# A change to a kernel

A Trainium2 kernel in Tile for eight cores. Each change is traced through the code before it is run; then its result is given, and at the end why.

## The inputs

From the reference program:

~~~python
kernel_name = 'mk_adj_preln_d2_adj_r2_e70964'
_drawn_inputs = setup_float32
def setup_float32(seed: int=0):
    np.random.seed(seed)
    _w = jnp.asarray
    def _rec_inputs():
        import jax
        import jax.numpy as jnp
        _gk = jax.random.key(0)
        x = -0.0005207 + 1.001 * jax.random.normal(jax.random.fold_in(_gk, 1), (4096, 128), jnp.float32)
        _a = jax.random.bernoulli(jax.random.fold_in(_gk, 2), 0.00195312, (4096, 4096))
        _a = jnp.logical_or(_a, jnp.swapaxes(_a, -1, -2))
        _a = jnp.logical_or(_a, jnp.eye(4096, dtype=bool))
        _af = _a.astype(jnp.float32)
        _af = _af * jax.random.uniform(jax.random.fold_in(_gk, 3), (4096, 4096), jnp.float32, 0.05, 2.05)
        adj = _af
        return (x, adj)
    x, adj = _rec_inputs()
    def _L0_gnn_setup():
        import jax, jax.numpy as jnp
        import numpy as np
        N = 4096
        D = 128
        CUTOFF = 1.0
        MU = 1.0
        SIGMA = 0.5
        def sensitivity(r, mu, sigma):
            return jnp.exp(-(1.0 / r - 1.0 / mu) ** 2 / (2.0 * sigma * sigma))
        key = jax.random.key(0)
        k_z, k_d, k_w = jax.random.split(key, 3)
        z = jax.random.normal(k_z, (N, D), dtype=jnp.float32)
        dist_matrix = jax.random.uniform(k_d, (N, N), dtype=jnp.float32) * 2.0 + 0.05
        W = jax.random.normal(k_w, (D, D), dtype=jnp.float32)
        B = jnp.zeros((D,), dtype=jnp.float32)
        return {'z': z, 'dist_matrix': dist_matrix, 'W': W, 'B': B}
    _L0_gnn_all = _L0_gnn_setup()
    _L0_gnn_in = {k: v for k, v in _L0_gnn_all.items() if k in ('W', 'B')}
    del _L0_gnn_all
    def _L1_gnn_setup():
        import jax, jax.numpy as jnp
        import numpy as np
        N = 4096
        D_IN = 128
        D_OUT = 128
        key = jax.random.key(0)
        k1, k2, k3 = jax.random.split(key, 3)
        x = jax.random.normal(k1, (N, D_IN), dtype=jnp.float32)
        adj = jax.random.uniform(k2, (N, N), dtype=jnp.float32)
        W = jax.random.normal(k3, (D_OUT, D_IN), dtype=jnp.float32) * (1.0 / np.sqrt(D_IN))
        return {'x': x, 'adj': adj, 'W': W}
    _L1_gnn_all = _L1_gnn_setup()
    _L1_gnn_in = {k: v for k, v in _L1_gnn_all.items() if k in ('W',)}
    del _L1_gnn_all
    return {'x': x, 'adj': adj, 'L0_gnn_W': _L0_gnn_in['W'], 'L0_gnn_B': _L0_gnn_in['B'], 'L1_gnn_W': _L1_gnn_in['W']}
def setup_float32(seed=0):
    import zlib
    import numpy as np
    out = dict(_drawn_inputs(seed))
    spreads = {'L0_gnn_B': (0.0, 0.435)}
    factors = {}
    for name, (base, spread) in spreads.items():
        noise = np.random.default_rng([zlib.crc32(name.encode()), seed]).standard_normal(out[name].shape)
        drawn = base * np.exp(spread * noise) if base else spread * noise
        out[name] = jnp.asarray(drawn.astype(out[name].dtype))
    for name, factor in factors.items():
        out[name] = (out[name] * factor).astype(out[name].dtype)
    return out
def setup_inputs():
    return {k: jnp.asarray(v).astype(jnp.bfloat16) for k, v in setup_float32(0).items()}
~~~

## The kernel

This version passes the check below.

~~~python
import math
from contextlib import ExitStack
import concourse.bass as bass
from concourse import mybir
from concourse.libnrt import get_dma_mask_from_physical, logical_to_physical_core_id
BF = mybir.dt.bfloat16
F16 = mybir.dt.float16
F32 = mybir.dt.float32
I16 = mybir.dt.int16
U16 = mybir.dt.uint16
AF = mybir.ActivationFunctionType
OP = mybir.AluOpType
ET = mybir.EngineType
ALL = [list(range(8))]
CH = 4
NCH = 8
W = CH * 512
EPS = 1e-5
GSCALE = math.sqrt(math.pi) / 2.0
ONE = 0x3F80
LOW = 0x3E00
PIECES = ((0, 1), (2, 3))
EARLY = (1, 1, 1)
PAIRS = (0, 1)
ORDER = """
    heat:T heat:T d0:V heat:T heat:T a0:V heat:T stats:V heat:T p0:G heat:T d1:V deg1:T rs:A a1:V
    heat:T ln0:A hn:V heat:T p1:G deg2:T ex0:A d2:V a2:V deg0:T hT:A ia01:G p2:V ln1:A hm:T d3:V
    deg3:T ia00:V ex1:A a3:V heat:T q2:G sq0:A d4:V deg4:T ia11_0:G ia10_0:V a4:V heat:T heat:T p3:V
    ln2:A p4:G eg0:A d5:V deg5:T a5:V heat:T q3:V heat:T p5:G q4:V ex2:A d6:V deg6:T msg:A a6:V
    ln3:A heat:T ln4:A heat:T p6:V q5:G ex3:A deg7:T d7:V ex4:A q6:V ip3_0:G ln5:A a7:V heat:T ln6:A
    heat:T p7:V rdy:G ex5:A heat:T heat:T ex6:A q7:V heat:T ip2_0:V ln7:A ip6_1:G ia31_0:V arrive:D
    heat:T dsb:V ex7:A heat:T ia30_0:V ip6_0:G dct:T ia20_0:V ia11_1:V ia21_0:V g1_0:A ia61_0:G
    ia60_0:V ip5_1:V ip4_0:V ip7_0:V g23_0:A ip4_1:G m1_0:T ia40_0:V ia71_0:V m0:T ia70_0:V ia41_0:G
    ip5_0:V ia10_1:V g67_0:A ip2_1:V m23_0:T ia50_0:G ia51_0:V ip3_1:V ia41_1:V heat:T ia61_1:V
    ia21_1:G dcc:V g45_0:A ip7_1:V m67_0:T ia20_1:V diag:G ia60_1:V ia31_1:V heat:T ia51_1:V
    ia30_1:V ia71_1:G g1_1:A m45_0:T ia50_1:V xT:V g23_1:A dinv:G heat:T xa:V ia70_1:V xm:T heat:T
    ia40_1:G xb:V heat:T g67_1:A vm:T m1_1:T xt:V xp:G m23_1:T xz:V g45_1:A m67_1:T o:T m45_1:T
"""
def input_shard_spec():
    rows = ("core_a", "core_b", "hbm")
    return {"x": (rows, None), "adj": (rows, None)}
def kernel(tc, ins, outs):
    nc = tc.nc
    x, adj, w0, b0, w1 = (ins[k] for k in ("x", "adj", "L0_gnn_W", "L0_gnn_B", "L1_gnn_W"))
    out = outs[0]
    V, S, G, T = nc.vector, nc.scalar, nc.gpsimd, nc.tensor
    with (
        tc.sbuf_pool(name="sb", bufs=1) as sb,
        tc.sbuf_pool(name="wk", bufs=2) as wk,
        tc.psum_pool(name="pa", bufs=1) as pa,
        tc.psum_pool(name="pm", bufs=2) as pm,
        tc.psum_pool(name="pl", bufs=1) as pl,
        tc.manual_schedule(engines={ET.Activation, ET.DVE, ET.PE, ET.Pool, ET.SP}),
        ExitStack() as stack,
    ):
        msg_all = sb.tile([128, 8, 4, 128], BF, name="msg_all")
        z_all = [sb.tile([128, 8, 128], BF, name=f"z_all{b}") for b in range(4)]
        o_all = [sb.tile([128, 8, len(g), 128], BF, name=f"o_all{q}") for q, g in enumerate(PIECES)]
        shared = [msg_all[:]] + [z[:] for z in z_all] + [o[:] for o in o_all]
        xn = sb.tile([128, 4, 128], BF, name="xn")
        at_all = sb.tile([128, NCH * W + 512], BF, name="at_all")
        at = [at_all[:, c * W:(c + 1) * W].rearrange("p (k i) -> p k i", k=CH) for c in range(NCH)]
        w0s = sb.tile([128, 128], BF, name="w0s")
        w1s = sb.tile([128, 128], BF, name="w1s")
        b0s = sb.tile([1, 128], BF, name="b0s")
        S.dma_start(out=xn[:], in_=x[:, :].rearrange("(b p) d -> p b d", p=128))
        S.preload_act_table_set("natural_log_exp_and_others")
        flips = []
        for c in range(NCH):
            flips.append(nc.sync.dma_start_transpose(out=at[c], in_=adj[:, c * 512:(c + 1) * 512]))
            if c == 4:
                nc.sync.dma_start(out=w0s[:], in_=w0[:, :])
                nc.sync.dma_start(out=b0s[:], in_=b0[:].rearrange("(o d) -> o d", o=1))
        nc.sync.dma_start(out=w1s[:], in_=w1[:, :])
        pid = G.partition_id()
        ident = sb.tile([128, 128], BF, name="ident")
        G.memset(ident[:], 1.0)
        G.affine_select(out=ident[:], in_=ident[:], compare_op=OP.is_equal, fill=0.0, base=0, pattern=[[-1, 128]], channel_multiplier=1)
        ident32 = sb.tile([128, 128], F32, name="ident32")
        G.tensor_copy(ident32[:], ident[:])
        cmat = sb.tile([128, 128], BF, name="cmat")
        V.memset(cmat[:], 0.0)
        ones = sb.tile([128, 128], BF, name="ones")
        V.memset(ones[:], 1.0)
        mean_bf = sb.tile([128, 1], BF, name="mean_bf")
        V.memset(mean_bf[:], 1.0 / 128)
        mean_f = sb.tile([128, 1], F32, name="mean_f")
        V.memset(mean_f[:], 1.0 / 128)
        bias = sb.tile([128, 4], F32, name="bias")
        V.memset(bias[:, 0:1], -math.sqrt(2.0))
        V.memset(bias[:, 1:2], -1.0)
        V.memset(bias[:, 2:3], -math.log(GSCALE))
        V.memset(bias[:, 3:4], -2.0 - math.log(GSCALE))
        half = sb.tile([128, 4], F32, name="half")
        V.memset(half[:], -0.5)
        st = sb.tile([128, 4, 6], F32, name="st")
        mv = sb.tile([128, 4, 2], F32, name="mv")
        rs = sb.tile([128, 4], F32, name="rs")
        hn = sb.tile([128, 4, 128], BF, name="hn")
        hT = sb.tile([128, 4, 128], BF, name="hT")
        msg = sb.tile([128, 4, 128], BF, name="msg")
        xT = sb.tile([128, 512], BF, name="xT")
        w1T = sb.tile([128, 128], BF, name="w1T")
        dsb = sb.tile([128, 512], F32, name="dsb")
        dc = sb.tile([128, 8], F32, name="dc")
        dinv = sb.tile([128, 4], F32, name="dinv")
        deg_ps = pa.tile([128, 512], F32, name="deg_ps", tag="deg")
        agg_ps = [pa.tile([128, 256], F32, name=f"agg_ps{h}", tag=f"agg{h}") for h in range(2)]
        p1s, p2s, lns, vs, ips = ({} for _ in range(5))
        aa = sb.tile([128, NCH, CH, 512], BF, name="aa")
        hps, mps, dcp = [], [], []
        link = {}
        heat = pl.tile([128, 512], F32, name="heat", tag="l2")
        def warm(n):
            for _ in range(n):
                T.matmul(heat[:], lhsT=ident[:], rhs=ident[:, None, :].broadcast_to([128, 4, 128]), start=True, stop=True)
        def evac(E, out, in_, relu=False):
            if E is S:
                S.activation(out=out, in_=in_, func=AF.Relu) if relu else S.copy(out, in_)
            elif relu:
                V.tensor_scalar(out=out, in0=in_, scalar1=0.0, scalar2=None, op0=OP.max)
            else:
                V.tensor_copy(out, in_)
        def exchange(dst, src, k, how):
            cc, sems = link["cc"], link["sems"]
            cc.remote_dma_broadcast_einops(dst[:], src, remote_sem=sems[k], repeat=how)
            cc.wait_inc(sems[k], 16, acquire=[dst[:]])
        warm(8)
        xps = []
        def t_stats(E):
            xps.append(pl.tile([128, 4, 128], BF, name="xps", tag="l0"))
            for b in range(4):
                T.transpose(xps[0][:, b, :], xn[:, b, :], ident[:])
            warm(2)
            for b in range(4):
                V.bn_stats(out=st[:, b, :], in_=xn[:, b, :])
            for b in range(4):
                V.bn_aggr(out=mv[:, b, :], in_=st[:, b, :])
            V.tensor_scalar(out=rs[:], in0=mv[:, :, 1], scalar1=EPS, scalar2=None, op0=OP.add)
        def t_rs(E):
            S.activation(out=rs[:], in_=rs[:], func=AF.Ln)
            S.activation(out=rs[:], in_=rs[:], func=AF.Exp, scale=-0.5)
        def t_hn(E):
            for b in range(4):
                V.tensor_scalar(out=hn[:, b, :], in0=xn[:, b, :], scalar1=mv[:, b, 0:1], scalar2=rs[:, b:b + 1], op0=OP.subtract, op1=OP.mult)
            V.tensor_scalar(out=cmat[:], in0=ident[:], scalar1=-1.0 / 128, scalar2=None, op0=OP.add)
            hps.append(pm.tile([128, 4, 128], BF, name="hps", tag="m"))
            for b in range(4):
                T.transpose(hps[0][:, b, :], hn[:, b, :], ident[:])
        def t_hT(E):
            evac(E, hT[:], hps[0][:], relu=True)
        def t_msg(E):
            evac(E, msg[:], mps[0][:])
        def t_xT(E):
            evac(E, xT[:], xps[0][:].rearrange("p b d -> p (b d)"))
        def t_rdy(E):
            cc = link["cc"] = stack.enter_context(tc.collective(replica_groups=ALL, shared_outs=shared, sems=9))
            link["sems"] = cc.sems
            for sig in cc.barrier_signals:
                for f in flips:
                    tc.add_manual_dep(sig, f.ins.name, mybir.DependencyInfo(mybir.DependencyClass.Sync, mybir.DependencyReason.DATA), reason="transposes first")
            exchange(msg_all, msg[:], 0, "R p b d -> S p R b d")
        def own(b):
            return slice(256 * (b // 2) + b % 2, 256 * (b // 2) + 256, 2)
        wpp = []
        def t_dsb(E):
            V.tensor_scalar(out=dsb[:], in0=deg_ps[:], scalar1=1.0, scalar2=None, op0=OP.add)
        def t_dct(E):
            wpp.append(pl.tile([128, 128], BF, name="wps", tag="l1"))
            T.transpose(wpp[0][:], w1s[:], ident[:])
            dcp.append(pm.tile([128, 8], F32, name="dc_ps", tag="m"))
            dc_ps = dcp[0]
            for b in range(4):
                T.matmul(dc_ps[:, b:b + 1], lhsT=dsb[:, b * 128:(b + 1) * 128], rhs=mean_f[:], start=True, stop=True)
            for b in range(4):
                T.matmul(dc_ps[:, 4 + b:5 + b], lhsT=dsb[:, own(b)], rhs=mean_f[:], start=True, stop=True)
        def t_dcc(E):
            V.tensor_copy(w1T[:], wpp[0][:])
            V.tensor_copy(dc[:], dcp[0][:])
        def t_hm(E):
            mps.append(pm.tile([128, 4, 128], F32, name="mps", tag="m"))
            for b in range(4):
                T.matmul(mps[0][:, b, :], lhsT=hT[:, b, :], rhs=w0s[:], start=True, stop=False)
                T.matmul(mps[0][:, b, :], lhsT=ones[0:1, :], rhs=b0s[:], start=False, stop=True)
        def t_d(E, c):
            d = aa[:, c]
            if E is S:
                S.activation(out=d.bitcast(I16), in_=at[c].bitcast(I16), func=AF.Copy, bias=-float(ONE))
            else:
                V.tensor_scalar(out=d.bitcast(I16), in0=at[c].bitcast(I16), scalar1=-ONE, scalar2=None, op0=OP.add)
        tally = []
        def t_deg(E, c):
            for k in range(CH):
                tally.append(k)
                T.matmul(deg_ps[:], lhsT=ones[:], rhs=at[c][:, k, :], start=len(tally) == 1, stop=len(tally) == CH * NCH)
        def t_a(E, c):
            a = aa[:, c]
            V.tensor_scalar(out=a.bitcast(U16), in0=a.bitcast(U16), scalar1=0x10000 + LOW - ONE, scalar2=ONE - 0x10000, op0=OP.max, op1=OP.add)
        def t_p(E, c):
            p1 = p1s[c] = wk.tile([128, 2, 512], F16, name="p1", bufs=8)
            E.tensor_tensor(out=p1[:], in0=aa[:, c, 0:2, :], in1=aa[:, c, 2:4, :], op=OP.mult)
        def t_q(E, c):
            p2 = p2s[c] = wk.tile([128, 512], F16, name="p2", bufs=8)
            E.tensor_tensor(out=p2[:], in0=p1s[c][:, 0, :], in1=p1s[c][:, 1, :], op=OP.mult)
        def t_ln(E, c):
            if c in PAIRS:
                ln = lns[c] = wk.tile([128, 2, 512], F32, name="lnp", bufs=1)
                S.activation(out=ln[:], in_=p1s[c][:], func=AF.Ln)
            else:
                ln = lns[c] = wk.tile([128, 512], F32, name="ln", bufs=2)
                S.activation(out=ln[:], in_=p2s[c][:], func=AF.Ln)
        def t_ex(E, c):
            if c in PAIRS:
                v = ips[c] = wk.tile([128, 2, 512], F16, name="ip", bufs=8)
            else:
                v = vs[c] = wk.tile([128, 512], F16, name="v", bufs=8)
            S.activation(out=v[:], in_=lns[c][:], func=AF.Exp, scale=-1.0)
        def cols(h):
            return slice(0, 512) if h is None else slice(256 * h, 256 * h + 256)
        def size(h):
            return 512 if h is None else 256
        def t_ip(E, c, h=None):
            if c not in ips:
                ips[c] = wk.tile([128, 2, 512], F16, name="ip", bufs=8)
            i = cols(h)
            E.tensor_tensor(out=ips[c][:, :, i], in0=vs[c][:, None, i].broadcast_to([128, 2, size(h)]), in1=p1s[c][:, :, i], op=OP.mult)
        def t_ia(E, c, t, h=None):
            i = cols(h)
            a = aa[:, c, (t if c in PAIRS else 1 - t)::2, i]
            E.tensor_tensor(out=a.bitcast(F16), in0=ips[c][:, t, None, i].broadcast_to([128, 2, size(h)]), in1=a, op=OP.mult)
        def t_g(E, cs, h=None):
            g = aa[:, cs[0]:cs[-1] + 1:max(1, cs[-1] - cs[0]), :, cols(h)]
            S.activation(out=g, in_=g.bitcast(F16), func=AF.Derivative_Erf, scale=math.sqrt(2.0), bias=bias[:, 0:1])
        def t_sq(E, c):
            u = aa[:, c].bitcast(F16)
            if E is S:
                S.activation(out=u, in_=u, func=AF.Square, bias=bias[:, 1:2])
            else:
                V.tensor_scalar(out=u, in0=u, scalar1=-1.0, scalar2=None, op0=OP.add)
                V.tensor_tensor(out=u, in0=u, in1=u, op=OP.mult)
        def t_eg(E, c):
            S.activation(out=aa[:, c], in_=aa[:, c].bitcast(F16), func=AF.Exp, scale=-2.0, bias=bias[:, 2:3])
        count = [0, 0]
        def gather(cs, h):
            for e in (0, 1) if h is None else (h,):
                for c in cs:
                    for k in range(CH):
                        count[e] += 1
                        T.matmul(agg_ps[e][:], lhsT=msg_all[:, c, (k + 2) % CH, :], rhs=aa[:, c, k, cols(e)], start=count[e] == 1, stop=count[e] == CH * NCH)
        x1b = sb.tile([128, 512], BF, name="x1b")
        xcb = sb.tile([128, 256], BF, name="xcb")
        sq1 = sb.tile([128, 512], BF, name="sq1")
        h1 = sb.tile([128, 512], BF, name="h1")
        tt = [sb.tile([128, 2], F32, name=f"t{q}") for q in range(2)]
        ss = [sb.tile([128, 2], F32, name=f"s{q}") for q in range(2)]
        z = [sb.tile([128, 128], BF, name=f"z{b}") for b in range(4)]
        xc = {}
        def chain_a(q):
            i = cols(q)
            V.scalar_tensor_tensor(out=x1b[:, i], in0=agg_ps[q][:], scalar=GSCALE, in1=xT[:, i], op0=OP.mult, op1=OP.add)
        def chain_m(q):
            i = cols(q)
            for j in range(1 + q):
                xc[q, j] = pm.tile([128, 256], F32, name=f"xc{q}{j}", tag="m")
                T.matmul(xc[q, j][:], lhsT=cmat[:], rhs=x1b[:, i], start=True, stop=True)
        def chain_b(q):
            i = cols(q)
            if q == 0:
                V.tensor_copy(xcb[:], xc[0, 0][:])
                V.tensor_tensor(out=sq1[:, i], in0=xcb[:], in1=xcb[:], op=OP.mult)
                V.tensor_scalar(out=h1[:, i], in0=xcb[:], scalar1=0.0, scalar2=None, op0=OP.max)
            else:
                S.activation(out=sq1[:, i], in_=xc[1, 0][:], func=AF.Square)
                V.tensor_scalar(out=h1[:, i], in0=xc[1, 1][:], scalar1=0.0, scalar2=None, op0=OP.max)
        zps, vps = {}, {}
        def chain_v(q, between=lambda: None):
            var_ps = vps[q] = pm.tile([128, 2], F32, name=f"var{q}", tag="m")
            z_ps = zps[q] = pm.tile([128, 2, 128], F32, name=f"zp{q}", tag="m")
            for b in range(2):
                T.matmul(var_ps[:, b:b + 1], lhsT=sq1[:, 256 * q + 128 * b:256 * q + 128 * b + 128], rhs=mean_bf[:], start=True, stop=True)
            between()
            for b in range(2):
                T.matmul(z_ps[:, b, :], lhsT=h1[:, 256 * q + 128 * b:256 * q + 128 * b + 128], rhs=w1T[:], start=True, stop=True)
        def chain_c(q):
            V.scalar_tensor_tensor(out=tt[q][:], in0=vps[q][:], scalar=EPS, in1=dc[:, 2 * q:2 * q + 2], op0=OP.add, op1=OP.mult)
        def chain_d(q):
            if q == 0:
                G.tensor_tensor(out=ss[q][:], in0=tt[q][:], in1=half[:, 0:2], op=OP.pow)
            else:
                S.activation(out=tt[q][:], in_=tt[q][:], func=AF.Ln)
                S.activation(out=ss[q][:], in_=tt[q][:], func=AF.Exp, scale=-0.5)
        def chain_e(q):
            for j in range(2):
                b = 2 * q + j
                V.tensor_scalar(out=z[b][:], in0=zps[q][:, j, :], scalar1=ss[q][:, j:j + 1], scalar2=None, op0=OP.mult)
                exchange(z_all[b], z[b][:], 1 + b, "R p d -> S p R d")
        x1n = []
        def residual(q):
            if q == 0:
                x1n.append(pa.tile([128, 4, 128], BF, name="x1n", tag="deg"))
            for b in (2 * q, 2 * q + 1):
                T.transpose(x1n[0][:, b, :], x1b[:, own(b)], ident[:])
        def t_diag(E):
            diag = at_all[:, bass.ds(pid * W, W + 512)].rearrange("p (k i) -> p k i", k=CH)[:, :, 0:128]
            G.tensor_tensor(out=diag, in0=diag, in1=ident[:, None, :].broadcast_to([128, CH, 128]), op=OP.add)
        def t_dinv(E):
            G.tensor_tensor(out=dinv[:], in0=dc[:, 4:8], in1=half[:], op=OP.pow)
        o_ps = []
        blocks = [(k, b) for k in (0, 1) for b in range(4)] + [(k, b) for g in ((0, 1), (2, 3)) for k in (2, 3) for b in g]
        def spread(n):
            if not o_ps:
                o_ps.extend(pl.tile([128, 128], F32, name=f"o_ps{b}", tag=f"l{b}") for b in range(3))
                o_ps.append(pa.tile([128, 128], F32, name="o_ps3", tag="agg0"))
            for _ in range(n):
                k, b = blocks.pop(0)
                for c in range(8):
                    T.matmul(o_ps[b][:], lhsT=at[c][:, k, own(b)], rhs=z_all[k][:, c, :], start=(k == 0 and c == 0), stop=(k == 3 and c == 7))
        plain = {
            "stats": t_stats, "rs": t_rs, "hn": t_hn, "hT": t_hT, "msg": t_msg, "xT": t_xT, "rdy": t_rdy,
            "dsb": t_dsb, "dcc": t_dcc, "diag": t_diag, "dinv": t_dinv,
            "dct": t_dct, "hm": t_hm, "arrive": lambda E: None,
            "xm": lambda E: chain_m(0), "vm": lambda E: chain_v(0), "xa": lambda E: chain_a(0), "xb": lambda E: chain_b(0), "xt": lambda E: chain_c(0),
            "xp": lambda E: chain_d(0), "xz": lambda E: (chain_e(0), residual(0)),
        }
        chunked = {"d": t_d, "deg": t_deg, "a": t_a, "p": t_p, "q": t_q, "ln": t_ln, "ex": t_ex, "sq": t_sq, "eg": t_eg}
        for word in ORDER.split():
            name, eng = word.split(":")
            E = {"V": V, "A": S, "G": G, "T": T, "D": None}[eng]
            body, _, tail = name.partition("_")
            kind = body.rstrip("0123456789")
            num = [int(ch) for ch in body[len(kind):]]
            h = int(tail) if tail else None
            if kind == "heat":
                warm(1)
            elif kind == "o":
                spread(1)
            elif kind == "m":
                gather(num, h)
            elif kind in plain:
                plain[kind](E)
            elif kind == "ia":
                t_ia(E, *num, h)
            elif kind == "ip":
                t_ip(E, *num, h)
            elif kind == "g":
                t_g(E, num, h)
            else:
                chunked[kind](E, *num)
        S.preload_act_table_set("natural_log_exp_and_others")
        chain_a(1)
        spread(EARLY[0])
        chain_m(1)
        chain_b(1)
        spread(EARLY[1])
        chain_v(1, lambda: spread(EARLY[2]))
        chain_c(1)
        chain_d(1)
        chain_e(1)
        spread(len(blocks) - 8)
        residual(1)
        spread(8)
        where = {b: (q, j) for q, g in enumerate(PIECES) for j, b in enumerate(g)}
        for b in range(4):
            rl = wk.tile([128, 128], F32, name="rl")
            S.activation(out=rl[:], in_=o_ps[b][:], func=AF.Relu, scale=dinv[:, b:b + 1])
            q, j = where[b]
            V.tensor_tensor(out=o_all[q][:, 0, j], in0=rl[:], in1=x1n[0][:, b, :], op=OP.add)
        orow = out[:, :].rearrange("(r g p b) d -> g p r b d", r=8, g=2, b=2)
        cc, sems = link["cc"], link["sems"]
        for arm in tc.SwitchCoreId([ET.Pool, ET.SP], n=256):
            base = arm.logical - arm.logical % 8
            phys = [logical_to_physical_core_id(base + r, arm.node_id_4) for r in range(8)]
            me = arm.logical % 8
            for k in range(4) if me else ():
                q, j = where[k]
                slot = 5 + 2 * q + me // 4
                cc.remote_dma(
                    o_all[q][:, me, j],
                    o_all[q][:, 0, j],
                    remote_sem=sems[slot],
                    pid=phys[0] % 8,
                    routing_id=arm.pa.rid,
                    dma_engine_mask=get_dma_mask_from_physical(phys[me], phys[0]),
                )
            if me == 0:
                count = [get_dma_mask_from_physical(p, phys[0]).bit_count() for p in phys]
                for q in range(2):
                    for k, ranks in enumerate((slice(0, 4), slice(4, 8))):
                        cc.wait_inc(sems[5 + 2 * q + k], 2 * sum(count[max(1, 4 * k):4 * k + 4]), acquire=[o_all[q][:, ranks]])
                        nc.sync.dma_start(out=orow[q][:, ranks], in_=o_all[q][:, ranks])
~~~

## The check

Each version is built for the chip and then run in the instruction-level simulator with its race detector on. The run must end, and the outputs must be finite and agree with the reference within bounds. A version can fail by a data race, a semaphore race, a deadlock, NaN or inf, wrong values, a read of memory that it has not written, or a refusal by the build. The simulator fills memory that was never written with NaN and refuses most reads of bytes that still belong to an earlier tile. Tile gives a tile its slot at its first write; tiles of one tag take their slots in the order in which the code first writes them, while other ready work may be reordered; a deadlock over slots is found when the kernel is built. The race detector takes semaphore waits and drains, with what follows from them, as order. Queue order serves between TensorE's matmuls and transposes, except in the row-tile case below; on another engine it does not order a compute instruction's write after an earlier compute instruction's read, whatever the distance. It also counts as data races, when nothing orders them, two engines on one PSUM bank and 32-partition quadrant, reads included; two matmuls from different row tiles of one tiling mode into one bank and quadrant; and two Pool instructions in which different Q7 cores both read or both write the same 16 partitions, the cores being counted from each operand's start partition. A wait on an engine's compute instruction covers its earlier compute instructions. Most reads of SBUF or PSUM bytes last written under another tensor's name are refused, padding included.

## Change 1, to the kernel above

~~~diff
--- before.py
+++ after.py
@@ -23,18 +23,19 @@
 EARLY = (1, 1, 1)
 PAIRS = (0, 1)
 ORDER = """
-    heat:T heat:T d0:V heat:T heat:T a0:V heat:T stats:V heat:T p0:G heat:T d1:V deg1:T rs:A a1:V
-    heat:T ln0:A hn:V heat:T p1:G deg2:T ex0:A d2:V a2:V deg0:T hT:A ia01:G p2:V ln1:A hm:T d3:V
-    deg3:T ia00:V ex1:A a3:V heat:T q2:G sq0:A d4:V deg4:T ia11_0:G ia10_0:V a4:V heat:T heat:T p3:V
-    ln2:A p4:G eg0:A d5:V deg5:T a5:V heat:T q3:V heat:T p5:G q4:V ex2:A d6:V deg6:T msg:A a6:V
-    ln3:A heat:T ln4:A heat:T p6:V q5:G ex3:A deg7:T d7:V ex4:A q6:V ip3_0:G ln5:A a7:V heat:T ln6:A
-    heat:T p7:V rdy:G ex5:A heat:T heat:T ex6:A q7:V heat:T ip2_0:V ln7:A ip6_1:G ia31_0:V arrive:D
-    heat:T dsb:V ex7:A heat:T ia30_0:V ip6_0:G dct:T ia20_0:V ia11_1:V ia21_0:V g1_0:A ia61_0:G
-    ia60_0:V ip5_1:V ip4_0:V ip7_0:V g23_0:A ip4_1:G m1_0:T ia40_0:V ia71_0:V m0:T ia70_0:V ia41_0:G
-    ip5_0:V ia10_1:V g67_0:A ip2_1:V m23_0:T ia50_0:G ia51_0:V ip3_1:V ia41_1:V heat:T ia61_1:V
-    ia21_1:G dcc:V g45_0:A ip7_1:V m67_0:T ia20_1:V diag:G ia60_1:V ia31_1:V heat:T ia51_1:V
-    ia30_1:V ia71_1:G g1_1:A m45_0:T ia50_1:V xT:V g23_1:A dinv:G heat:T xa:V ia70_1:V xm:T heat:T
-    ia40_1:G xb:V heat:T g67_1:A vm:T m1_1:T xt:V xp:G m23_1:T xz:V g45_1:A m67_1:T o:T m45_1:T
+    heat:T heat:T d0:V heat:T heat:T a0:V heat:T stats:V heat:T p0:G heat:T deg1:T d1:V rs:A a1:V
+    heat:T ln0:A hn:V heat:T p1:G heat:T ex0:A d2:V heat:T heat:T a2:V heat:T hT:A ia01:V heat:T
+    p2:G ln1:A deg3:T d3:V ia00:V ex1:A deg0:T a3:V sq0:A p3:G d4:V deg4:T a4:V hm:T q2:V heat:T
+    p4:V eg0:A q3:G deg5:T d5:V a5:V q4:G heat:T ln2:A heat:T p5:V heat:T ln3:A d6:V q5:G heat:T
+    ex3:A heat:T a6:V ln4:A heat:T ia11_0:G p6:V heat:T ln5:A deg7:T ex2:A d7:V q6:G ex5:A a7:V
+    deg2:T ex4:A ip3_0:G p7:V ln6:A deg6:T ex6:A q7:V ip4_0:G ip2_0:V ln7:A msg:V heat:T ex7:A
+    heat:T ia10_0:V rdy:G ia31_0:V heat:T ia21_0:V heat:T ip5_0:V heat:T dsb:V ia30_0:G arrive:D
+    g1_0:A ia20_0:V dct:T ia51_0:V ia40_0:G ip7_0:V g23_0:A ip2_1:V ia41_0:V ip6_0:G ia50_0:V
+    ip4_1:V heat:T ia10_1:V g45_0:A ia71_0:V ia20_1:G m23_0:T dcc:V ia70_0:V ip3_1:V ip6_1:G m1_0:T
+    ip7_1:V ia61_0:V ia41_1:V g7_0:A m45_0:T ia60_0:V ia70_1:G ia40_1:V ia30_1:V g6_0:A m7_0:T
+    ia71_1:V ia31_1:G ip5_1:V m0:T ia21_1:V g7_1:A ia11_1:V ia60_1:G xT:V m6_0:T g23_1:A heat:T xa:V
+    ia51_1:G ia50_1:V xm:T m7_1:T xb:V heat:T g45_1:A ia61_1:V vm:T m23_1:T xt:V xp:G diag:G xz:V
+    heat:T g1_1:A m45_1:T dinv:G g6_1:A m1_1:T m6_1:T
 """
 def input_shard_spec():
     rows = ("core_a", "core_b", "hbm")
@@ -204,10 +205,10 @@
             E.tensor_tensor(out=p2[:], in0=p1s[c][:, 0, :], in1=p1s[c][:, 1, :], op=OP.mult)
         def t_ln(E, c):
             if c in PAIRS:
-                ln = lns[c] = wk.tile([128, 2, 512], F32, name="lnp", bufs=1)
+                ln = lns[c] = wk.tile([128, 2, 512], F32, name="lnp", bufs=2)
                 S.activation(out=ln[:], in_=p1s[c][:], func=AF.Ln)
             else:
-                ln = lns[c] = wk.tile([128, 512], F32, name="ln", bufs=2)
+                ln = lns[c] = wk.tile([128, 512], F32, name="ln", bufs=4)
                 S.activation(out=ln[:], in_=p2s[c][:], func=AF.Ln)
         def t_ex(E, c):
             if c in PAIRS:
@@ -384,7 +385,9 @@
                 )
             if me == 0:
                 count = [get_dma_mask_from_physical(p, phys[0]).bit_count() for p in phys]
-                for q in range(2):
-                    for k, ranks in enumerate((slice(0, 4), slice(4, 8))):
+                for q, parts in enumerate(((slice(0, 4), slice(4, 8)), (slice(1, 4), slice(4, 8)))):
+                    if q == 1:
+                        nc.sync.dma_start(out=orow[1][:, 0:1], in_=o_all[1][:, 0:1])
+                    for k, ranks in enumerate(parts):
                         cc.wait_inc(sems[5 + 2 * q + k], 2 * sum(count[max(1, 4 * k):4 * k + 4]), acquire=[o_all[q][:, ranks]])
                         nc.sync.dma_start(out=orow[q][:, ranks], in_=o_all[q][:, ranks])
~~~

### Trace

1. The diff, hunk by hunk.
   - `ORDER` is rewritten. Tasks move between queues (`msg` A to V, `ia01` G to V, `p3` to G and so on), `g67` is split into `g7` and `g6`, and `o:T` disappears. This touches `aa`, the `p1`/`p2`/`ln`/`v`/`ip` tags, and PSUM tags `deg`, `agg0`, `agg1`, `m`, `l0` to `l2`.
   - `lnp` goes from `bufs=1` to 2 and `ln` from 2 to 4.
   - The tail on rank 0 sends `o_all[1][:, 0:1]` on its own before the waits of q=1, whose first slice becomes 1:4. Semaphores 7 and 8 are concerned.

2. Is every preparation task present once, and in dependency order? For c=0 to 7, `d`, `a` and `p` appear in that order: `d6:V` on the fourth line, `a6:V` and `p6:V` on the fifth; `d7:V`, `a7:V` on the fifth and `p7:V` on the sixth. Each `q` for 2 to 7 follows its `p`: `p2:G` then `q2:V`, `p3:G` then `q3:G`, `p7:V` then `q7:V`. Each `ln` follows its source, with `ln1` after `p1` and `ln7` after `q7`. Each `ex` follows its `ln`. No dictionary is read before its key exists.

3. Do the inverses find their inputs?
   - `ip4_0:G` follows `ex4:A`, `ip2_0:V` follows `ex2:A`, `ip5_0:V` follows `ex5:A`, and `ip7_0` and `ip6_0` come after `ex7` and `ex6`.
   - Each chunk 2 to 7 has its `_0` piece first, which creates the tile, then `_1`.
   - Each chunk 1 to 7 has four `ia` tasks. For 6: `ia61_0`, `ia60_0`, `ia60_1`, `ia61_1`. For 5: `ia51_0`, `ia50_0`, `ia51_1`, `ia50_1`. Each follows the `ip` half that it reads.
   - Chunk 0 has `ia01`, `ia00`, `sq0`, `eg0` in order.

   Since `t_ia` overwrites `aa` in place, every `p` reader must be older in the code. The first `ia` of a chunk depends on a chain from its `p`, so it is.

4. Do the Gaussians cover all columns before the gathers? `g23_0` comes after `ia31_0`, `ia21_0`, `ia30_0`, `ia20_0`. `g45_0` follows `ia51_0`, `ia40_0`, `ia41_0`, `ia50_0`. `g23_1` follows `ia30_1`, `ia31_1`, `ia21_1`, `ia20_1`, and `g45_1` follows `ia50_1`. `g6_1` is after `ia61_1`. A single-chunk `num=[7]` gives `aa[:, 7:8:max(1, 0)]`, one chunk and step 1, the form already valid for `g1`.

5. The accumulation flags, counted by hand.
   - Half 0: m23_0 (8), m1_0 (12), m45_0 (20), m7_0 (24), m0 (28), m6_0 (32). The start falls on m23_0 and the stop on the last of m6_0. `xa` follows m6_0.
   - Half 1: m0 (4), m7_1 (8), m23_1 (16), m45_1 (24), m1_1 (28), m6_1 (32). `chain_a(1)` follows the loop.
   - `tally`: deg1, 3, 0, 4, 5, 7, 2, 6 make 32, and `dsb:V` is after deg6.

   The Trainium skill's PSUM page says a starting matmul clears bits over its bank and quadrants. `deg`, `agg0` and `agg1` are separate tiles in separate banks, so no open group loses its bits.

6. Does a PSUM slot circle form? Tag `m` has two slots: `hps` 0, `mps` 1, `dc_ps` 0 (after `hT`), `xc00` 1 (after `msg:V`, sixth line, while `xm` is on the twelfth), `var0` 0 (after `dcc`), `zp0` 1 (after `xb`, ahead of `vm`). Then `xc10` and `xc11` take what `xt` and `xz` free. All freeing reads precede in the code. `x1n` takes `deg` after `dsb`. The four `o_ps` tiles now start after the loop: `l0` is freed by `xT`, `l1` by `dcc`, `l2` by the last heat, `agg0` by `xa`. Every queue follows code order and each awaited instruction is older, so no cycle arises.

7. Does removing `o:T` leave blocks uncomputed? Sixteen blocks: `EARLY` takes 3, leaving 13; `spread(len(blocks) - 8)` takes 5; `spread(8)` takes the rest. All five k=0..1 extras are still exchanges sent before, and `z_all[2]` first appears in the last 8, after `chain_e(1)`.

8. Is moving `msg` to V safe? `evac` then calls `V.tensor_copy` from float32 PSUM into bf16 SBUF, a legal VectorE read. `rdy:G` on the seventh line comes after it, and all `m` tasks come after `rdy`. `link` exists before `xz`.

9. Does moving `diag:G` behind `xp` break a reader? It rewrites diagonal blocks of `at_all`. The `d` and `deg` readers are long before, the `spread` readers all after the loop, and tracked accesses order both sides. `dinv:G` follows `dcc`. No new task gives GpSimd a PSUM operand; all Pool tasks use SBUF and start at partition 0.

10. The logarithm slots. ACT order is ln2, ln3, ex3, ln4, ln5, ex2, ex5, ex4, ln6, ex6, ln7, ex7. Four slots hold ln2 to ln5; ln6 takes one freed by ex3 or ex2. With two slots ln4 and ln5 would have needed ex2, so four are required and supplied. Space grows by 4096 + 4096 bytes; the pools total about 172 KB per partition against roughly 208 KiB usable, far from the limit.

11. The tail. Could the early DMA read bytes a peer still writes? Peers have `me` from 1 to 7 and write `o_all[q][:, me, j]`; index 0 is written only by the local `V.tensor_tensor`, a tracked producer. Shapes are [128, 1, 2, 128] on both sides. The wait values use `count[1:4]` and `count[4:8]`, unchanged, and semaphores 7 and 8 keep one wait each. Output rows 0, 1:4 and 4:8 are disjoint and together complete.

12. Weighing: no task is missing or early, the start and stop counts land right, slots free in code order, and the tail covers all rows. The riskiest new access is the unacquired read of `o_all[1][:, 0:1]`, closed by `o_all[q][:, 0, j]` being written only locally. The forecast is that the check passes, with residual doubt about cross-core waits whose queue is not printed.

Verdict before the run: it passes the check (chance of passing: 89 in 100).

### Result

The version passed the check.

## Why change 1 passed

A near version deadlocked:

~~~text
concourse.bass_interp.DeadlockException: Deadlock detected!
Tile ln_331 (needed by I-332, InstActivation from kernel.py::212) is waiting for a slot of tag 'ln' (without tag= or offset=, a tile's tag is its name) of pool 'wk' (bufs=2); all of that tag's slots are held by ln_308, ln_324.
If the tiles on a line above must be live at the same time, raise bufs= for their tag or give some of them another tag.
Core 0, ins I-338, InstActivation from kernel.py::218 deadlocked waiting for instruction I-332, InstActivation from kernel.py::212 to start in instruction I-338
[cut]
~~~

From that version to this one:

~~~diff
--- before.py
+++ after.py
@@ -206,8 +206,8 @@
         def t_ln(E, c):
             if c in PAIRS:
-                ln = lns[c] = wk.tile([128, 2, 512], F32, name="lnp", bufs=1)
+                ln = lns[c] = wk.tile([128, 2, 512], F32, name="lnp", bufs=2)
                 S.activation(out=ln[:], in_=p1s[c][:], func=AF.Ln)
             else:
-                ln = lns[c] = wk.tile([128, 512], F32, name="ln", bufs=2)
+                ln = lns[c] = wk.tile([128, 512], F32, name="ln", bufs=4)
                 S.activation(out=ln[:], in_=p2s[c][:], func=AF.Ln)
         def t_ex(E, c):
@@ -386,6 +386,8 @@
             if me == 0:
                 count = [get_dma_mask_from_physical(p, phys[0]).bit_count() for p in phys]
-                for q in range(2):
-                    for k, ranks in enumerate((slice(0, 4), slice(4, 8))):
+                for q, parts in enumerate(((slice(0, 4), slice(4, 8)), (slice(1, 4), slice(4, 8)))):
+                    if q == 1:
+                        nc.sync.dma_start(out=orow[1][:, 0:1], in_=o_all[1][:, 0:1])
+                    for k, ranks in enumerate(parts):
                         cc.wait_inc(sems[5 + 2 * q + k], 2 * sum(count[max(1, 4 * k):4 * k + 4]), acquire=[o_all[q][:, ranks]])
                         nc.sync.dma_start(out=orow[q][:, ranks], in_=o_all[q][:, ranks])
~~~

The risk is the slots of tag `ln` under the new `ORDER`. From `ln2:A`, the `ln` and `ex` tasks on ScalarE run `ln2, ln3, ex3, ln4, ln5, ex2, ex5, ex4, ln6, ex6, ln7, ex7`. `ex3` releases the tile of `ln3`, so the most live at once is three: those of `ln2`, `ln4` and `ln5`.

With `bufs=2` the logarithm of chunk 5 (`ln5`) has no slot. In the near version `ln_331` waits while `ln_308` and `ln_324` hold both; by the order these are likely `ln2` and `ln4`. The tile of `ln2` is freed only by `ex2`, which stands behind `ln5` on the same queue: `I-338` (an activation at the line of `t_ex`) waits for `I-332` to start. The deciding rule, stated by the message, is that a tile needs a free slot of its tag; that the circle closes comes from the code's order.

The line `name="ln", bufs=4` opens it with one slot to spare. The old order peaked at two (`ln3` and `ln4`, then `ln5` and `ln6`), so `bufs=2` was enough there. `lnp` runs `ln0, ex0, ln1, ex1`, so one slot would hold it.

Space is no obstacle: the two edits add 8192 bytes per partition.

On a chip. No chip run of this version is shown, and a pass in the simulator leaves that open.

The trace in hindsight. The forecast was right. Step 10 decided it, by listing the ScalarE order and seeing that `ln5` would wait for `ex2`. Two of its phrases are false. "four are required" : three are, since `ex3` frees the tile of `ln3` before `ln4` is written. "With two slots ln4 and ln5 would have needed ex2" : `ln4` takes that freed slot, and only `ln5` needs `ex2`, which fits the message naming one waiting tile. The recounts of 32 matmuls per accumulator, the sixteen blocks, and the 4096 + 4096 bytes hold. Step 12's doubt about cross-core waits is settled: `cc.wait_inc` itself holds no engine here, and the accesses to the acquired slices wait, which index 0 does not need because it is written locally.

To carry over. When a reordering on one engine under `tc.manual_schedule` moves a consumer behind later producers of the same tag, count the tiles live at each producer and compare the peak with `bufs=`; if only a read queued behind the waiting producer can free a slot, it is a deadlock found at build.
